# A change to a kernel

A Trainium2 kernel in raw Bass. Each change is traced through the code before it is run; then its result is given, and at the end why.

## The inputs

The reference program's inputs, by name, type and shape:

~~~text
x: float32 [8, 256, 1024]
ctx_4096: float32 [8, 256, 1024]
L0_xattn_Wq: float32 [1024, 1024]
L0_xattn_bq: float32 [1024]
L0_xattn_Wk: float32 [1024, 1024]
L0_xattn_bk: float32 [1024]
L0_ffn_qweight: int32 [128, 1024]
L0_ffn_qzeros: int32 [8, 128]
L0_ffn_scales: float32 [8, 1024]
L0_ffn_bias: float32 [1024]
L0_ffn_g_idx: int32 [1024]
~~~

## The kernel

This version passes the check below. Parts that the changes do not touch are left out, as marked.

~~~python
from contextlib import ExitStack
import concourse.bass as bass
from concourse import mybir
ALU = mybir.AluOpType
ACT = mybir.ActivationFunctionType
AX_X = mybir.AxisListType.X
F32 = mybir.dt.float32
F32R = mybir.dt.float32r
BF16 = mybir.dt.bfloat16
I32 = mybir.dt.int32
P = 128
HALF = 512
EPS = 1e-5
NIB = 4
MASK = (1 << NIB) - 1
QUADRANTS = (0, 32, 64)
def wait(eng, sem, events):
    if not (isinstance(events, int) and events <= 0):
        eng.wait_ge(sem, events)
class Count:
    def __init__(self, sem, start=0):
        self.sem, self.start = sem, start
    def wait(self, eng, events):
        if isinstance(events, int) and events <= 0:
            return
        eng.wait_ge(self.sem, events + self.start)
class Order:
    def __init__(self, eng, sem):
        self.eng, self.sem, self.base, self.k = eng, sem, 0, 0
    def link(self, ins):
        ins.then_inc(self.sem, 1)
        self.k += 1
        self.eng.wait_ge(self.sem, self.base + self.k)
# ... lines 34 to 36 left out
    def enter(self, turn, per_turn):
        self.start, self.per_turn = self.base + self.k, per_turn
        self.base, self.k = self.start + turn * per_turn, 0
    def leave(self, turns):
        assert self.k == self.per_turn, (self.k, self.per_turn)
        self.base, self.k = self.start + turns * self.per_turn, 0
def xattn_ffn_kernel(nc, x, ctx, Wq, bq, Wk, bk, qweight, qzeros, scales, bias, g_idx, out):
    B, S, D = x.shape
    G = scales.shape[0]
    assert ctx.shape == x.shape and S == 2 * P and D == 2 * HALF and bq.shape[0] == D
    NB = D // P
    QT = S // P
# ... lines 49 to 52 left out
    x_rows = x.rearrange("b (t p) d -> b p t d", p=P)
# ... lines 54 to 59 left out
    with ExitStack() as stack:
        def sb(name, shape, dt):
            return stack.enter_context(nc.sbuf_tensor(name, shape, dt))
        def sem(name):
            return stack.enter_context(nc.semaphore(name))
        started = []
        def count(name, start):
            started.append(Count(sem(name), start))
# ... lines 68 to 79 stand in the diff
        cn_hi, cn_lo = part(6, QT), part(7, QT)
        yT_hi = [shared[:, (2 * i) * D:(2 * i + 1) * D] for i in range(2)]
        yT_lo = [shared[:, (2 * i + 1) * D:(2 * i + 2) * D] for i in range(2)]
        wf = sb("wf", [P, NB, D], F32)
        xin = sb("xin", [P, QT, D], F32)
        cin = sb("cin", [P, QT, D], F32)
        xres = sb("xres", [P, QT, D], F32)
        prob = sb("prob", [P, QT, S], F32)
        wq_pt = sb("wq_pt", [P, 2 * D], F32R)
        wq_hi = wq_pt[:, 0:D].rearrange("p (c i) -> p c i", c=NB)
        wq_lo = wq_pt[:, D:2 * D].rearrange("p (c i) -> p c i", c=NB)
# ... lines 91 to 109 stand in the diff
        bsum = sb("bsum", [P, 2], F32)
        stats = sb("stats", [P, QT, 2, 6], F32)
        mv = sb("mv", [P, QT, 2], F32)
        rstd = sb("rstd", [P, QT], F32)
        power = sb("power", [P, QT], F32)
        cnew = sb("cnew", [P, QT], F32)
        ccur = sb("ccur", [P, QT], F32)
# ... lines 117 to 119 left out
        esum = sb("esum", [P, QT], F32)
        rsum = sb("rsum", [P, QT], F32)
        ones2 = sb("ones2", [P, 2], F32)
        bank = [stack.enter_context(nc.psum_tensor(f"bank{i}", [P, HALF], F32)) for i in range(8)]
        s_small = sem("small_loaded")
        s_tab = [sem(f"table_loaded{i}") for i in range(3)]
        s_const = sem("constants_made")
        s_wkl = [sem(f"wk_loaded{i}") for i in range(4)]
# ... lines 128 to 139 stand in the diff
        s_sc, s_eb, s_e = sem("scored"), sem("exp_bias"), sem("exp_done")
        s_ptr, s_phi, s_plo = sem("prob_transposed"), sem("pT_hi_done"), sem("pT_lo_done")
# ... lines 142 to 148 stand in the diff
        s_ytr, s_yhi, s_ylo = sem("yn_transposed"), sem("yT_hi_done"), count("yT_lo_done", 1)
        s_ff, s_o = count("ffn_summed", 1), count("out_done", 4)
# ... lines 151 to 153 left out
        wk_stage = [cin[:, 0, :], cin[:, 1, :], xin[:, 0, :], xin[:, 1, :]]
        wq_stage = [xres[:, i, :].rearrange("p (c i) -> p c i", c=NB) for i in range(2)]
# ... lines 156 to 166 stand in the diff
        block = stack.enter_context(nc.Block())
        NU = NB // 2
# ... lines 169 to 173 left out
            return v.rearrange("p a n -> p (a n)")
        @block.sync
# ... lines 176 to 201 stand in the diff
                load_wq(b + 2, slot)
# ... lines 203 to 205 left out
            def load_x(b):
                wait(sp, s_xtr, NU * b)
                wait(sp, s_dot, b)
                sp.dma_start(xin[:, :, :], x_rows[b]).then_inc(s_xl, 16)
            def batch(b, ahead=2):
# ... lines 211 to 220 left out
                if not (isinstance(b, int) and b == 0):
                    s_x1.wait(sp, 4 * b)
                    sp.dma_start(x1_batches[b - 1], xres[:, :, :]).then_inc(s_x1st.sem, 16)
                if ahead >= 1:
# ... lines 225 to 231 stand in the diff
                batch(b)
            batch(B - 2, ahead=1)
            batch(B - 1, ahead=0)
            sp.wait_ge(s_cnlo, 4 * B)
# ... lines 236 to 258 left out
        def _(pool):
            order = Order(pool, s_pool)
            order.link(pool.memset(ident[:, :], 0.0))
# ... lines 262 to 267 stand in the diff
            pool.memset(zz[:, :], 0.0).then_inc(s_const, 1)
# ... lines 269 to 271 left out
            pool.sem_inc(s_const, 1)
            def rsqrt(n, stat, var, done, made):
                pool.wait_ge(stat, n)
# ... lines 275 to 286 stand in the diff
                for h in range(2 * QT):
                    kt, cols = h // 2, slice(h % 2 * HALF, (h % 2 + 1) * HALF)
                    pool.wait_ge(s_cnhi, QT * b + kt + 1)
# ... lines 290 to 297 left out
            def tile_rsqrt(t):
                rsqrt(t + 1, s_ystat, mv[:, 0, 1:2], s_yrstd, rstd[:, 0:1])
# ... lines 300 to 308 stand in the diff
            tile_rsqrt(1)
# ... lines 310 to 319 left out
        @block.scalar
# ... lines 321 to 348 stand in the diff
            proj(LOOP_M, 0)
            proj(LOOP_M, 1, last=True)
            def x_hi(b, u):
                act.wait_ge(s_xtr, NU * b + u + 1)
                wait(act, s_t, NB * (b - 1) + 2 * u + 2)
                copy(flat(xT_hi[:, blocks(u), :]), bank[5][:, :]).then_inc(s_xhi, 1)
            def c_hi(b, u):
# ... lines 356 to 366 stand in the diff
                copy(pT_hi.rearrange("p k q -> p (k q)"), bank[4][:, :]).then_inc(s_phi, 1)
            def exps(b):
                act.wait_ge(s_eb, b + 1)
                wait(act, s_ptr, b)
                s_x1.wait(act, 4 * b)
# ... lines 372 to 380 stand in the diff
                        x_hi(b + 1, x_unit_after[i])
# ... lines 382 to 384 left out
                if first:
                    act.wait_ge(s_cons, 2)
                for j in range(NB):
                    act.activation(tT_hi[:, j, :], bank[j // 2][:, j % 2 * S:(j % 2 + 1) * S], ACT.Identity,
# ... lines 389 to 394 stand in the diff
                    copy(cn_hi[:, kt, :], cin[:, kt, :]).then_inc(s_cnhi, 1)
                exps(b)
            batch(0)
            with act.Fori(1, B - 2) as b:
# ... lines 399 to 415 stand in the diff
            for j in range(UNROLL - 1):
                y_hi(UNROLL * LOOP_F + j + 1, (j + 1) % 2)
        @block.vector
        def _(dve):
            order = Order(dve, s_dve)
            def low(out_, full, hi, done):
                return dve.tensor_tensor(out_, full, hi.bitcast(F32), ALU.subtract).then_inc(done, 1)
            def wq_split(b, slot, h):
                cs = slice(4 * h, 4 * h + 4)
                dve.wait_ge(s_wqhi, 2 * b + h + 1)
# ... lines 426 to 441 stand in the diff
            order.link(dve.tensor_tensor(gid_f, gid_f, gid_i, ALU.add))
            order.link(dve.tensor_scalar(gid[:, :], gid_f, 0.0, float(G - 1), ALU.max, ALU.min))
            dve.wait_ge(s_tab[2], 32)
# ... lines 445 to 448 left out
            dve.tensor_scalar(zz[0:G, :], qz_n, 2.0, 0.5, ALU.add, ALU.mult).then_inc(s_tbl, 1)
            gid_t = gid[:, :].rearrange("g (q t) -> g t q", t=PACK)
# ... lines 451 to 493 stand in the diff
                order.link(ins)
                dve.tensor_scalar(mv[:, :, 1], mv[:, :, 1], EPS, None, ALU.add).then_inc(s_stat, 1)
# ... lines 496 to 513 stand in the diff
            def c_lo(b, u):
                dve.wait_ge(s_chi, NU * b + u + 1)
                low(flat(cT_lo[:, blocks(u), :]), bank[6][:, :], flat(cT_hi[:, blocks(u), :]), s_clo)
            def p_lo(b):
                dve.wait_ge(s_phi, b + 1)
                low(pT_lo.rearrange("p k q -> p (k q)"), bank[4][:, :], pT_hi.rearrange("p k q -> p (k q)"), s_plo)
# ... lines 520 to 534 stand in the diff
                order.link(dve.tensor_tensor(nmax[:, :], rmax[:, :], ccur[:, :], ALU.add))
# ... lines 536 to 549 stand in the diff
                    ins = dve.bn_stats(stats[:, 0, h, :], y_slot[j][:, h * HALF:(h + 1) * HALF])
                order.link_apart(ins, s_pass)
                order.link(dve.bn_aggr(mv[:, 0, :], stats[:, 0, :, :].rearrange("p h s -> p (h s)")))
                dve.tensor_scalar(mv[:, 0, 1:2], mv[:, 0, 1:2], EPS, None, ALU.add).then_inc(s_ystat, 1)
            def y_apply(t, j):
                dve.wait_ge(s_yrstd, t + 1)
                wait(dve, s_ytr, 2 * (t - 1))
                dve.tensor_scalar(yn_slot[j % 2].rearrange("p (t q) -> p q t", t=PACK),
                                  y_slot[j].rearrange("p (q t) -> p q t", t=PACK), mv[:, 0, 0:1], rstd[:, 0:1],
# ... lines 559 to 614 stand in the diff
            def tile(k, j, ahead=2):
# ... lines 616 to 635 left out
        def _(pe):
            def three(out_, a_hi, a_lo, b_hi, b_lo, start, stop):
                pe.matmul(out_, a_hi, b_hi, start=start, stop=False, skip_group_check=True)
                pe.matmul(out_, a_hi, b_lo, start=False, stop=False, skip_group_check=True)
# ... lines 640 to 713 stand in the diff
                        o, f = i * S + t * P, (2 * u + i) * P
                        ins = pe.transpose(bank[6][:, o:o + P], cin[:, t, f:f + P], ident[:, :])
                ins.then_inc(s_ctr, 1)
            def p_tr(b):
                pe.wait_ge(s_e, QT * (b + 1))
                for kt in range(QT):
                    for q in range(QT):
                        o = kt * S + q * P
                        ins = pe.transpose(bank[4][:, o:o + P], prob[:, q, kt * P:(kt + 1) * P], ident[:, :])
                ins.then_inc(s_ptr, 1)
# ... lines 724 to 744 stand in the diff
                        qs = slice(q * P, (q + 1) * P)
# ... lines 746 to 755 stand in the diff
                for i in range(NB):
                    pe.wait_ge(s_xlo, NU * b + i // 2 + 1)
                    for j in range(NB):
                        js = slice(j * P, (j + 1) * P)
# ... lines 760 to 771 stand in the diff
                    pv(b - 1)
# ... lines 773 to 778 left out
            def y_tr(t, par):
                pe.wait_ge(s_yn, t + 1)
# ... lines 781 to 793 stand in the diff
                    cols = slice(h * HALF, (h + 1) * HALF)
                    s_o.wait(pe, 2 * (t - 2) + h + 1)
                    for n in range(NB):
# ... lines 797 to 803 stand in the diff
                    ins.then_inc(s_ff.sem, 1)
                    if h == 0 and ahead:
                        if j == 0 and not isinstance(k, int):
                            s_x1.wait(pe, 4 * B)
# ... lines 808 to 828 left out
~~~

## The check

Each version is built for the chip and then run in the instruction-level simulator with its race detector on. The run must end, and the outputs must be finite and agree with the reference within bounds. A version can fail by a data race, a semaphore race, a deadlock, NaN or inf, wrong values, a read of memory that it has not written, or a refusal by the build. The simulator fills memory that was never written with NaN and refuses most reads of bytes that still belong to an earlier tile.

## Change 1, to the kernel above

~~~diff
--- before.py
+++ after.py
@@ -68,12 +68,14 @@
             return started[-1]
         proj_hi = sb("proj_hi", [P, NB, D], F32R)
         proj_lo = sb("proj_lo", [P, NB, D], F32R)
-        shared = sb("shared", [P, 16 * D], F32R)
+        DW = D + 2
+        SEG = DW // 3
+        shared = sb("shared", [P, 2 * NB * DW], F32R)
         def part(n, *dims):
             v = shared[:, n * 2 * D:(n + 1) * 2 * D]
             return v.rearrange("p (a n) -> p a n", a=dims[0])
-        wk_hi = shared[:, 0:NB * D].rearrange("p (c j) -> p c j", c=NB)
-        wk_lo = shared[:, NB * D:2 * NB * D].rearrange("p (c j) -> p c j", c=NB)
+        wk_hi = shared[:, 0:NB * DW].rearrange("p (c j) -> p c j", c=NB)
+        wk_lo = shared[:, NB * DW:2 * NB * DW].rearrange("p (c j) -> p c j", c=NB)
         xT_hi, xT_lo = part(0, NB), part(1, NB)
         tT_hi, tT_lo = part(2, NB), part(3, NB)
         cT_hi, cT_lo = part(4, NB), part(5, NB)
@@ -91,19 +93,21 @@
         pT_hi = wq_pt[:, 0:QT * S].rearrange("p (k q) -> p k q", k=QT)
         pT_lo = wq_pt[:, D:D + QT * S].rearrange("p (k q) -> p k q", k=QT)
         wrow = sb("wrow", [P, D], F32)
-        packed = wrow[:, :].bitcast(I32)
-        nibble = prob[:, :, :].rearrange("p a b -> p (a b)").bitcast(I32)
+        packed = wf[:, NB - 1, :].bitcast(I32)
+        junk = wf[:, NB - 2, :]
+        x_first = wf[:, 0:QT, :]
+        urow = wf[0:2, 3, :]
         KT = QUADRANTS[-1] + G
         gid = sb("gid", [KT, D], BF16)
-        s3_all = sb("s3", [P, D], BF16)
-        s3 = s3_all[0:KT, :]
+        s3 = sb("s3", [KT, D], BF16)
         zz = sb("zz", [KT, D], BF16)
         onehot = sb("onehot", [KT, P], BF16)
         ident = sb("ident", [P, P], F32)
         pid = sb("pid", [KT, 1], F32)
         pidi = sb("pidi", [KT, 1], I32)
         bcols = sb("bcols", [P, 2, NB], F32)
-        bhl = sb("bhl", [P, 2, NB, 2], F32R)
+        bhl_wide = sb("bhl", [P, 2 * NB + P - 2], F32R)
+        bhl = bhl_wide[:, 0:2 * NB].rearrange("p (c two) -> p c two", two=2)
         ucol = sb("ucol", [P, NB], F32)
         wcol = sb("wcol", [P, NB], F32)
         bb = sb("bb", [P, NB], F32)
@@ -128,12 +132,12 @@
         s_wkhi, s_wklo = sem("wk_hi"), sem("wk_lo")
         s_wql = [sem(f"wq_loaded{i}") for i in range(2)]
         s_wqhi, s_wqlo, s_wqused = sem("wq_hi"), sem("wq_lo"), sem("wq_used")
-        s_m, s_mhi, s_mlo = sem("proj_summed"), sem("proj_hi_done"), count("proj_lo_done", 4)
-        s_wcol = count("wcol_done", 2)
+        s_m, s_mhi, s_mlo = sem("proj_summed"), sem("proj_hi_done"), count("proj_lo_done", 6)
+        s_wcol, s_urow, s_ucol = sem("wcol_done"), sem("urow_copied"), sem("ucol_summed")
         s_bhl, s_tbl, s_oh = sem("bias_parts"), sem("tables_made"), sem("onehot_made")
         s_g, s_w = sem("gathered"), count("weights_half_made", 1)
         s_u, s_wr, s_wrow, s_cons = sem("u_summed"), sem("wrow_summed"), sem("wrow_copied"), sem("u_beta_done")
-        s_xl, s_stat, s_rstd, s_xn = sem("x_loaded"), sem("ln_stats"), sem("ln_rstd"), sem("xn_done")
+        s_x0, s_xl, s_stat, s_rstd, s_xn = sem("first_x_loaded"), sem("x_loaded"), sem("ln_stats"), sem("ln_rstd"), sem("xn_done")
         s_xtr, s_xhi, s_xlo = sem("xn_transposed"), sem("xT_hi_done"), sem("xT_lo_done")
         s_cl, s_ctr, s_chi, s_clo = sem("ctx_loaded"), sem("ctx_transposed"), sem("cT_hi_done"), sem("cT_lo_done")
         s_t, s_thi, s_tlo = sem("t_step"), sem("tT_hi_done"), sem("tT_lo_done")
@@ -142,7 +146,7 @@
         s_cnhi, s_cnlo = sem("cn_hi_done"), sem("cn_lo_done")
         s_pv, s_x1, s_xrl, s_x1st = count("pv_summed", 1), count("x1_done", 1), sem("xres_loaded"), count("x1_stored", 1)
         s_dot = sem("row_terms")
-        s_whi, s_wlo, s_wlo2 = sem("w_hi_done"), sem("w_lo_first_half"), sem("w_lo_second_half")
+        s_whi, s_wlo = [[sem(f"w_{n}_done{i}") for i in range(2)] for n in ("hi", "lo")]
         s_yl = [sem(f"x1_loaded{i}") for i in range(4)]
         s_bias = sem("bias_loaded")
         s_ystat, s_yrstd, s_yn, s_yb = sem("y_stats"), sem("y_rstd"), sem("yn_done"), sem("x1_plus_bias")
@@ -156,11 +160,14 @@
         y_slot = [xin[:, 0, :], xin[:, 1, :], cin[:, 0, :], cin[:, 1, :]]
         yn_slot = [wrow[:, :], xres[:, 0, :]]
         bias_rows = xres[:, 1, :]
-        gid_i = wf[0:KT, 7, :].bitcast(I32)
-        gid_f = wf[0:KT, 6, :]
+        y_bank = [[bank[5], bank[6]], [bank[7], bank[4]]]
+        def pv_bank(g, last):
+            return bank[7] if g % 2 == 0 else bank[3 if last else 6]
+        gid_i = wf[0:KT, 4, :].bitcast(I32)
+        gid_f = wf[0:KT, 3, :]
         sc_f = wf[0:KT, 5, :]
-        qz = wf[0:G, 3, 0:P].bitcast(I32)
-        qz_n = wf[0:G, 2, :].bitcast(I32)
+        qz = wf[0:G, 2, 0:P].bitcast(I32)
+        qz_n = wf[0:G, 6, :].bitcast(I32)
         LOOP_M = NB // 2 - 1
         UNROLL = 4
         LOOP_F = TILES // UNROLL - 1
@@ -176,26 +183,27 @@
         def _(sp):
             for c in started:
                 sp.sem_inc(c.sem, c.start)
-            for r, row in enumerate((bq, bk)):
-                sp.dma_start(bcols[:, r, :], row.rearrange("(p c) -> p c", c=NB)).then_inc(s_small, 16)
             def load_wq(b, slot):
                 sp.dma_start(wq_stage[slot], wq_rows[:, :, bass.ds(b * P, P)]).then_inc(s_wql[slot], 16)
             load_wq(0, 0)
             for c in range(NB):
+                if c == 1:
+                    for r, row in enumerate((bq, bk)):
+                        sp.dma_start(bcols[:, r, :], row.rearrange("(p c) -> p c", c=NB)).then_inc(s_small, 16)
                 if c >= 4:
                     sp.wait_ge(s_wklo, c - 3)
                 sp.dma_start(wk_stage[c % 4], wk_rows[:, c, :]).then_inc(s_wkl[c % 4], 16)
-                if c == 3:
-                    load_wq(1, 1)
-                    sp.wait_ge(s_const, 5)
-                    for q in QUADRANTS:
-                        sp.dma_start(gid_i[q:q + G, :], g_idx.rearrange("(o n) -> o n", o=1).broadcast_to([G, D])
-                                     ).then_inc(s_tab[0], 16)
-                        sp.dma_start(sc_f[q:q + G, :], scales).then_inc(s_tab[1], 16)
-                    sp.dma_start(qz, qzeros).then_inc(s_tab[2], 16)
-                    sp.dma_start(packed, qweight).then_inc(s_tab[2], 16)
+            load_wq(1, 1)
+            sp.wait_ge(s_const, 6)
+            for q in QUADRANTS:
+                sp.dma_start(gid_i[q:q + G, :], g_idx.rearrange("(o n) -> o n", o=1).broadcast_to([G, D])
+                             ).then_inc(s_tab[0], 16)
+                sp.dma_start(sc_f[q:q + G, :], scales).then_inc(s_tab[1], 16)
+            sp.dma_start(qz, qzeros).then_inc(s_tab[2], 16)
+            sp.dma_start(packed, qweight).then_inc(s_tab[2], 16)
+            sp.dma_start(x_first, x_rows[0]).then_inc(s_x0, 16)
             sp.wait_ge(s_wklo, NB)
-            sp.dma_start(xin[:, :, :], x_rows[0]).then_inc(s_xl, 16)
+            sp.dma_start(xin[:, :, :], x_rows[1]).then_inc(s_xl, 16)
             sp.dma_start(cin[:, :, :], ctx_rows[0]).then_inc(s_cl, 16)
             def wq_turn(b, slot):
                 sp.wait_ge(s_wqlo, 2 * b + 2)
@@ -225,7 +233,6 @@
                     sp.wait_ge(s_cnlo, 4 * b + 4)
                     sp.wait_ge(s_ctr, NU * b + NU)
                     sp.dma_start(cin[:, :, :], ctx_rows[b + 1]).then_inc(s_cl, 16)
-            load_x(1)
             sp.wait_ge(s_wqlo, 2 * NB)
             batch(0)
             with sp.Fori(1, B - 2) as b:
@@ -262,6 +269,7 @@
             pool.affine_select(out=ident[:, :], in_=ident[:, :], compare_op=ALU.not_equal, fill=1.0,
                                base=0, pattern=[[-1, P]], channel_multiplier=1).then_inc(s_const, 1)
             pool.memset(power[:, :], -0.5).then_inc(s_const, 1)
+            pool.memset(bhl_wide[:, 2 * NB:].bitcast(F32), 0.0).then_inc(s_const, 1)
             pool.memset(ones2[:, :], 1.0).then_inc(s_const, 1)
             pool.memset(gid_i, 0).then_inc(s_const, 1)
             pool.memset(sc_f, 0.0).then_inc(s_const, 1)
@@ -275,12 +283,12 @@
                 pool.tensor_tensor(made, var, power[:, 0:made.shape[1]], ALU.pow).then_inc(done, 1)
             pool.wait_ge(s_tab[1], 16 * len(QUADRANTS))
             order.link(pool.tensor_tensor(sc_f, sc_f, sc_f, ALU.add))
-            order.link(pool.tensor_copy(s3, sc_f))
+            order.link(pool.tensor_copy(s3[:, :], sc_f))
             for lo, hi in ((32, 64), (64, KT), (64, KT)):
                 order.link(pool.tensor_tensor(sc_f[lo:hi, :], sc_f[lo:hi, :], s3[lo:hi, :], ALU.subtract))
                 order.link(pool.tensor_copy(s3[lo:hi, :], sc_f[lo:hi, :]))
             pool.sem_inc(s_tbl, 1)
-            pool.wait_ge(s_const, 6)
+            pool.wait_ge(s_const, 7)
             rsqrt(1, s_stat, mv[:, :, 1], s_rstd, rstd[:, :])
             rsqrt(2, s_stat, mv[:, :, 1], s_rstd, rstd[:, :])
             def batch(b, ahead=2):
@@ -300,9 +308,9 @@
             tile_rsqrt(0)
             batch(B - 1, ahead=0)
             for t in range(NB // 2, NB):
-                pool.wait_ge(s_whi, t + 1)
+                pool.wait_ge(s_whi[1], t - 3)
                 pool.tensor_tensor(proj_lo[:, t, :], wf[:, t, :], proj_hi[:, t, :].bitcast(F32),
-                                   ALU.subtract).then_inc(s_wlo2, 1)
+                                   ALU.subtract).then_inc(s_wlo[1], 1)
             def add_bias(t, j):
                 pool.wait_ge(s_yn, t + 1)
                 pool.tensor_tensor(y_slot[j], y_slot[j], bias_rows, ALU.add).then_inc(s_yb, 1)
@@ -321,28 +329,33 @@
         def _(act):
             def copy(out_, in_):
                 return act.activation(out_, in_, ACT.Copy)
-            act.wait_ge(s_small, 32)
-            copy(bhl[:, :, :, 0], bcols[:, :, :]).then_inc(s_bhl, 1)
             def wq_split(b, slot, n_loaded, h, first=False):
                 cs = slice(4 * h, 4 * h + 4)
                 if h == 0:
                     act.wait_ge(s_wql[slot], n_loaded)
                 if not first:
-                    act.wait_ge(s_wqused, 2 * b - 1 + h)
+                    act.wait_ge(*((s_wqused, b) if h == 0 else (s_m, 3 * b)))
                 copy(wq_hi[:, cs, :], wq_stage[slot][:, cs, :]).then_inc(s_wqhi, 1)
             wq_split(0, 0, 16, 0, first=True)
-            wq_split(0, 0, 16, 1, first=True)
             for c in range(NB):
+                if c == 1:
+                    wq_split(0, 0, 16, 1, first=True)
+                if c == 3:
+                    act.wait_ge(s_small, 32)
+                    copy(bhl[:, :, 0], bcols[:, 0, :]).then_inc(s_bhl, 1)
+                    for i in range(2):
+                        copy(wk_hi[:, :, D + i], bcols[:, 1, :]).then_inc(s_bhl, 1)
                 act.wait_ge(s_wkl[c % 4], 16 * (c // 4 + 1))
-                copy(wk_hi[:, c, :], wk_stage[c % 4]).then_inc(s_wkhi, 1)
+                copy(wk_hi[:, c, 0:D], wk_stage[c % 4]).then_inc(s_wkhi, 1)
             def proj(k, par, last=False):
                 b = 2 * k + par
                 for h in range(2):
                     if not last:
                         wq_split(b + 1, 1 - par, 16 * (k + 1 + par), h)
-                for h in range(2):
-                    act.wait_ge(s_m, 2 * b + h + 1)
-                    copy(proj_hi[:, b, h * HALF:(h + 1) * HALF], bank[2 * par + h][:, :]).then_inc(s_mhi, 1)
+                for n in range(3):
+                    act.wait_ge(s_m, 3 * b + n + 1)
+                    cols = slice(n * SEG, min((n + 1) * SEG, D))
+                    copy(proj_hi[:, b, cols], bank[3 * par + n][:, 0:cols.stop - cols.start]).then_inc(s_mhi, 1)
             with act.Fori(0, LOOP_M) as k:
                 proj(k, 0)
                 proj(k, 1)
@@ -356,11 +369,17 @@
                 act.wait_ge(s_ctr, NU * b + u + 1)
                 wait(act, s_sc, b)
                 copy(flat(cT_hi[:, blocks(u), :]), bank[6][:, :]).then_inc(s_chi, 1)
-            act.wait_ge(s_wr, 1)
-            copy(wrow[:, 0:HALF], bank[0][:, :]).then_inc(s_wrow, 1)
-            copy(wrow[:, HALF:D], bank[1][:, :]).then_inc(s_wrow, 1)
-            for u in range(NU):
-                x_hi(0, u)
+            x_hi(0, 0)
+            act.wait_ge(s_u, 1)
+            for h in range(2):
+                copy(urow[:, h * HALF:(h + 1) * HALF], bank[6 + h][0:2, :]).then_inc(s_urow, 1)
+            def first_after(i):
+                if i < 3:
+                    x_hi(0, i + 1)
+                if i == 0:
+                    for h in range(2):
+                        act.wait_ge(s_wr, h + 1)
+                        copy(wrow[:, h * HALF:(h + 1) * HALF], bank[4 + 3 * h][:, :]).then_inc(s_wrow, 1)
             def p_hi(b):
                 act.wait_ge(s_ptr, b + 1)
                 s_pv.wait(act, 4 * b)
@@ -372,9 +391,14 @@
                 for q in range(QT):
                     act.activation(prob[:, q, :], bank[4][:, q * S:(q + 1) * S], ACT.Exp, bias=ebias[:, q:q + 1],
                                    scale=SCALE, accum_out=esum[:, q:q + 1]).then_inc(s_e, 1)
+            def w_hi(t):
+                s_w.wait(act, 2 * t + 2)
+                copy(proj_hi[:, t, :], wf[:, t, :]).then_inc(s_whi[t // 4], 1)
             def batch(b, ahead=2):
                 first = isinstance(b, int) and b == 0
                 for i in range(NB):
+                    if first:
+                        first_after(i)
                     if i == 1 and not first:
                         p_hi(b - 1)
                     if ahead and i in x_unit_after:
@@ -389,6 +413,9 @@
                                    bias=ucol[:, j:j + 1]).then_inc(s_thi, 1)
                 if ahead:
                     x_hi(b + 1, NU - 1)
+                if not ahead:
+                    for t in range(NB // 2, NB):
+                        w_hi(t)
                 s_pv.wait(act, 4 * b)
                 act.wait_ge(s_cl, 16 * (b + 1))
                 for kt in range(QT):
@@ -399,17 +426,16 @@
                 batch(b)
             batch(B - 2, ahead=1)
             batch(B - 1, ahead=0)
-            for t in range(NB):
-                copy(proj_hi[:, t, :], wf[:, t, :]).then_inc(s_whi, 1)
-                if t == 1:
-                    p_hi(B - 1)
             def y_hi(t, par):
                 for h in range(2):
                     act.wait_ge(s_ytr, 2 * t + h + 1)
                     s_ff.wait(act, 2 * (t - 1))
-                    copy(yT_hi[par][:, h * HALF:(h + 1) * HALF], bank[4 + 2 * par + h][:, :]).then_inc(s_yhi, 1)
-            s_pv.wait(act, 4 * B)
+                    copy(yT_hi[par][:, h * HALF:(h + 1) * HALF], y_bank[par][h][:, :]).then_inc(s_yhi, 1)
+            w_hi(0)
             y_hi(0, 0)
+            p_hi(B - 1)
+            for t in range(1, NB // 2):
+                w_hi(t)
             with act.Fori(0, LOOP_F) as k:
                 for j in range(UNROLL):
                     y_hi(UNROLL * k + j + 1, (j + 1) % 2)
@@ -426,16 +452,20 @@
                 low(wq_lo[:, cs, :], wq_stage[slot][:, cs, :], wq_hi[:, cs, :], s_wqlo)
             def wk_split(c):
                 dve.wait_ge(s_wkhi, c + 1)
-                low(wk_lo[:, c, :], wk_stage[c % 4], wk_hi[:, c, :], s_wklo)
-            dve.wait_ge(s_bhl, 1)
-            low(bhl[:, :, :, 1], bcols[:, :, :], bhl[:, :, :, 0], s_bhl)
+                low(wk_lo[:, c, 0:D], wk_stage[c % 4], wk_hi[:, c, 0:D], s_wklo)
             wq_split(0, 0, 0)
-            wq_split(0, 0, 1)
             for c in range(NB):
+                if c == 1:
+                    wq_split(0, 0, 1)
+                if c == 4:
+                    dve.wait_ge(s_bhl, 3)
+                    low(bhl[:, :, 1], bcols[:, 0, :], bhl[:, :, 0], s_bhl)
+                    for i in range(2):
+                        low(wk_lo[:, :, D + i], bcols[:, 1, :], wk_hi[:, :, D + i], s_bhl)
                 wk_split(c)
             order.link(dve.tensor_tensor(bb[:, :], bcols[:, 0, :], bcols[:, 1, :], ALU.mult))
             dve.tensor_reduce(bsum[:, 0:1], bb[:, :], AX_X, ALU.add).then_inc(s_cons, 1)
-            dve.wait_ge(s_const, 7)
+            dve.wait_ge(s_const, 8)
             order.link(dve.tensor_copy(pid[:, :], pidi[:, :]))
             dve.wait_ge(s_tab[0], 16 * len(QUADRANTS))
             order.link(dve.tensor_scalar(gid_f, gid_i, 0.0, float(G), ALU.is_lt, ALU.mult))
@@ -451,43 +481,43 @@
             def pick(t):
                 wait(dve, s_g, 2 * t)
                 dve.tensor_scalar(onehot[:, :], gid_t[:, t, :], pid[:, 0:1], None, ALU.is_equal).then_inc(s_oh, 1)
-            pick(0)
-            def weights(t, par, h):
+                if isinstance(t, int) and t == 0:
+                    dve.wait_ge(s_xtr, NU)
+                order.link(dve.tensor_single_scalar(wf[:, t, :].bitcast(I32), packed, MASK, ALU.bitwise_and))
+                if not isinstance(t, int) or t < NB - 1:
+                    order.link(dve.tensor_single_scalar(packed, packed, NIB, ALU.logical_shift_right))
+            def weights(t, h):
                 cols = slice(h * HALF, (h + 1) * HALF)
-                order.link(dve.tensor_scalar(nibble, packed[:, cols], NIB * par, MASK,
-                                             ALU.logical_shift_right, ALU.bitwise_and))
                 dve.wait_ge(s_g, 2 * t + h + 1)
-                order.link(dve.scalar_tensor_tensor(out=wf[:, t, cols], in0=nibble, scalar=0.0, in1=bank[4][:, :],
-                                                    op0=ALU.not_equal, op1=ALU.subtract))
-                dve.tensor_tensor(wf[:, t, cols], wf[:, t, cols], bank[5][:, :], ALU.mult).then_inc(s_w.sem, 1)
+                order.link(dve.scalar_tensor_tensor(out=wf[:, t, cols], in0=wf[:, t, cols].bitcast(I32), scalar=0.0,
+                                                    in1=bank[4][:, :], op0=ALU.not_equal, op1=ALU.subtract))
+                dve.tensor_tensor(wf[:, t, cols], wf[:, t, cols], bank[7][:, :], ALU.mult).then_inc(s_w.sem, 1)
             def proj(k, par, last=False):
                 b = 2 * k + par
-                weights(b, par, 0)
-                if not last:
-                    wq_split(b + 1, 1 - par, 0)
-                weights(b, par, 1)
-                if not last:
-                    pick(b + 1)
-                if par:
-                    order.link(dve.tensor_single_scalar(packed, packed, 2 * NIB, ALU.logical_shift_right))
-                if not last:
-                    wq_split(b + 1, 1 - par, 1)
                 for h in range(2):
-                    dve.wait_ge(s_mhi, 2 * b + h + 1)
-                    cols = slice(h * HALF, (h + 1) * HALF)
-                    low(proj_lo[:, b, cols], bank[2 * par + h][:, :], proj_hi[:, b, cols], s_mlo.sem)
-                dve.wait_ge(s_wqused, 2 * b + 2)
-                dve.tensor_reduce(wcol[:, bass.ds(b, 1)], bank[6 + par][:, 0:2], AX_X, ALU.add).then_inc(s_wcol.sem, 1)
+                    if not last:
+                        wq_split(b + 1, 1 - par, h)
+                for n in range(3):
+                    dve.wait_ge(s_mhi, 3 * b + n + 1)
+                    cols = slice(n * SEG, min((n + 1) * SEG, D))
+                    width = cols.stop - cols.start
+                    if n == 2:
+                        dve.tensor_copy(wcol[:, bass.ds(b, 1)], bank[3 * par + n][:, width:width + 1]).then_inc(s_wcol, 1)
+                    low(proj_lo[:, b, cols], bank[3 * par + n][:, 0:width], proj_hi[:, b, cols], s_mlo.sem)
             with dve.Fori(0, LOOP_M) as k:
-                order.enter(k, 9)
                 proj(k, 0)
                 proj(k, 1)
-            order.leave(LOOP_M)
+            def x_of(b):
+                return x_first if isinstance(b, int) and b == 0 else xin[:, :, :]
             def ln_stats(b):
-                dve.wait_ge(s_xl, 16 * (b + 1))
+                if isinstance(b, int) and b == 0:
+                    dve.wait_ge(s_x0, 16)
+                else:
+                    dve.wait_ge(s_xl, 16 * b)
+                src = x_of(b)
                 for t in range(QT):
                     for h in range(2):
-                        ins = dve.bn_stats(stats[:, t, h, :], xin[:, t, h * HALF:(h + 1) * HALF])
+                        ins = dve.bn_stats(stats[:, t, h, :], src[:, t, h * HALF:(h + 1) * HALF])
                 order.link_apart(ins, s_pass)
                 for t in range(QT):
                     ins = dve.bn_aggr(mv[:, t, :], stats[:, t, :, :].rearrange("p h s -> p (h s)"))
@@ -496,18 +526,14 @@
             def ln_apply(b):
                 dve.wait_ge(s_rstd, b + 1)
                 for t in range(QT):
-                    dve.tensor_scalar(xin[:, t, :], xin[:, t, :], mv[:, t, 0:1], rstd[:, t:t + 1],
+                    dve.tensor_scalar(x_of(b)[:, t, :], x_of(b)[:, t, :], mv[:, t, 0:1], rstd[:, t:t + 1],
                                       ALU.subtract, ALU.mult).then_inc(s_xn, 1)
             ln_stats(0)
+            ln_apply(0)
             proj(LOOP_M, 0)
-            ln_apply(0)
+            ln_stats(1)
+            ln_apply(1)
             proj(LOOP_M, 1, last=True)
-            dve.wait_ge(s_u, 1)
-            dve.tensor_reduce(ucol[:, :], bank[6][:, 16:32].rearrange("p (j two) -> p j two", two=2),
-                              AX_X, ALU.add).then_inc(s_cons, 1)
-            dve.wait_ge(s_wr, 1)
-            dve.tensor_copy(bsum[:, 1:2], bank[2][:, 0:1]).then_inc(s_cons, 1)
-            dve.wait_ge(s_cons, 3)
             def x_lo(b, u):
                 dve.wait_ge(s_xhi, NU * b + u + 1)
                 low(flat(xT_lo[:, blocks(u), :]), bank[5][:, :], flat(xT_hi[:, blocks(u), :]), s_xlo)
@@ -520,15 +546,21 @@
             def row_terms(b):
                 dve.wait_ge(s_xn, QT * (b + 1))
                 for t in range(QT):
-                    order.link(dve.tensor_tensor_reduce(s3_all[:, :], xin[:, t, :], wrow[:, :], 1.0, 0.0,
+                    order.link(dve.tensor_tensor_reduce(junk, x_of(b)[:, t, :], wrow[:, :], 1.0, 0.0,
                                                         ALU.mult, ALU.add, cnew[:, t:t + 1]))
                 dve.sem_inc(s_dot, 1)
-            for u in range(NU):
-                x_lo(0, u)
-            dve.wait_ge(s_wrow, 2)
-            row_terms(0)
-            ln_stats(1)
-            ln_apply(1)
+            x_lo(0, 0)
+            def first_after(i):
+                if i < 3:
+                    x_lo(0, i + 1)
+                if i == 1:
+                    dve.wait_ge(s_ucol, 1)
+                    dve.tensor_copy(ucol[:, :], bank[6][:, 0:2 * NB].rearrange("p (j two) -> p j two", two=2)[:, :, 0]
+                                    ).then_inc(s_cons, 1)
+                    dve.tensor_copy(bsum[:, 1:2], bank[6][:, 2 * NB:2 * NB + 1]).then_inc(s_cons, 1)
+                    dve.wait_ge(s_cons, 3)
+                    dve.wait_ge(s_wrow, 2)
+                    row_terms(0)
             def softmax_bias(b):
                 dve.wait_ge(s_sc, b + 1)
                 order.link(dve.tensor_reduce(rmax[:, :], bank[4][:, :].rearrange("p (q s) -> p q s", q=QT), AX_X, ALU.max))
@@ -536,14 +568,15 @@
                 order.link(dve.tensor_scalar(nmax[:, :], nmax[:, :], -SCALE, None, ALU.mult))
                 dve.scalar_tensor_tensor(out=ebias[:, :], in0=ccur[:, :], scalar=SCALE, in1=nmax[:, :],
                                          op0=ALU.mult, op1=ALU.add).then_inc(s_eb, 1)
-            def residual(b, first=None):
-                order.link(dve.reciprocal(rsum[:, :], esum[:, :]))
-                dve.wait_ge(s_xrl, 16 * (b + 1))
-                for g in range(4):
-                    q, cols = g // 2, slice(g % 2 * HALF, (g % 2 + 1) * HALF)
-                    s_pv.wait(dve, 4 * b + g + 1)
-                    dve.scalar_tensor_tensor(out=xres[:, q, cols], in0=bank[7 - g % 2][:, :], scalar=rsum[:, q:q + 1],
-                                             in1=xres[:, q, cols], op0=ALU.mult, op1=ALU.add).then_inc(s_x1.sem, 1)
+            def residual(b, g, last=False):
+                if g == 0:
+                    dve.wait_ge(s_e, QT * (b + 1))
+                    order.link(dve.reciprocal(rsum[:, :], esum[:, :]))
+                    dve.wait_ge(s_xrl, 16 * (b + 1))
+                q, cols = g // 2, slice(g % 2 * HALF, (g % 2 + 1) * HALF)
+                s_pv.wait(dve, 4 * b + g + 1)
+                dve.scalar_tensor_tensor(out=xres[:, q, cols], in0=pv_bank(g, last)[:, :], scalar=rsum[:, q:q + 1],
+                                         in1=xres[:, q, cols], op0=ALU.mult, op1=ALU.add).then_inc(s_x1.sem, 1)
             def y_stats(t, j, turn):
                 dve.wait_ge(s_yl[j], 16 * (turn + 1))
                 for h in range(2):
@@ -559,56 +592,69 @@
                                   ALU.subtract, ALU.mult).then_inc(s_yn, 1)
             def batch(b, ahead=2):
                 first = isinstance(b, int) and b == 0
-                wait(dve, s_eb, b)
-                order.link(dve.tensor_scalar(ccur[:, :], cnew[:, :], bsum[:, 1:2], None, ALU.add))
+                def current_terms():
+                    wait(dve, s_eb, b)
+                    order.link(dve.tensor_scalar(ccur[:, :], cnew[:, :], bsum[:, 1:2], None, ALU.add))
+                if not first:
+                    current_terms()
+                    if ahead:
+                        row_terms(b + 1)
                 for i in range(NB):
+                    if first:
+                        first_after(i)
+                        if i == 1:
+                            current_terms()
+                            row_terms(1)
                     if i == 1 and not first:
                         p_lo(b - 1)
                     if ahead and i in x_unit_after:
                         x_lo(b + 1, x_unit_after[i])
-                    if i == 2 and ahead:
-                        row_terms(b + 1)
                     if i == 2 and not ahead:
                         y_stats(0, 0, 0)
                         y_apply(0, 0)
                     if i in c_unit_after:
                         c_lo(b, c_unit_after[i])
+                    if i == 3:
+                        pick(b)
+                    if i in (4, 6):
+                        weights(b, (i - 4) // 2)
                 for j in range(NB):
                     dve.wait_ge(s_thi, NB * b + 2 * (j // 2) + 2)
                     dve.scalar_tensor_tensor(out=tT_lo[:, j, :], in0=bank[j // 2][:, j % 2 * S:(j % 2 + 1) * S],
                                              scalar=ucol[:, j:j + 1], in1=tT_hi[:, j, :].bitcast(F32),
                                              op0=ALU.add, op1=ALU.subtract).then_inc(s_tlo, 1)
+                    if not first and j in (3, 5, 7):
+                        residual(b - 1, (j - 3) // 2)
                 if ahead:
                     x_lo(b + 1, NU - 1)
                 if not first:
-                    dve.wait_ge(s_e, QT * b)
-                    residual(b - 1)
+                    residual(b - 1, 3)
                 if ahead == 2:
                     ln_stats(b + 2)
                     ln_apply(b + 2)
                 softmax_bias(b)
             batch(0)
             with dve.Fori(1, B - 2) as b:
-                order.enter(b - 1, 9)
+                order.enter(b - 1, 13)
                 batch(b)
             order.leave(B - 3)
             batch(B - 2, ahead=1)
             batch(B - 1, ahead=0)
             def w_lo(t):
-                dve.wait_ge(s_whi, t + 1)
-                low(proj_lo[:, t, :], wf[:, t, :], proj_hi[:, t, :], s_wlo)
+                dve.wait_ge(s_whi[0], t + 1)
+                low(proj_lo[:, t, :], wf[:, t, :], proj_hi[:, t, :], s_wlo[0])
             def y_lo(t, par):
                 for h in range(2):
                     dve.wait_ge(s_yhi, 2 * t + h + 1)
                     cols = slice(h * HALF, (h + 1) * HALF)
-                    low(yT_lo[par][:, cols], bank[4 + 2 * par + h][:, :], yT_hi[par][:, cols], s_ylo.sem)
+                    low(yT_lo[par][:, cols], y_bank[par][h][:, :], yT_hi[par][:, cols], s_ylo.sem)
             w_lo(0)
+            y_lo(0, 0)
             p_lo(B - 1)
             for t in range(1, NB // 2):
                 w_lo(t)
-            dve.wait_ge(s_e, QT * B)
-            residual(B - 1)
-            y_lo(0, 0)
+            for g in range(4):
+                residual(B - 1, g, last=True)
             y_stats(1, 1, 0)
             s_x1st.wait(dve, 16 * B)
             y_apply(1, 1)
@@ -640,74 +686,84 @@
                 return pe.matmul(out_, a_lo, b_hi, start=False, stop=stop, skip_group_check=True)
             def gather(t, h):
                 cols = slice(h * HALF, (h + 1) * HALF)
+                if isinstance(t, int) and t == 0 and h == 0:
+                    pe.wait_ge(s_tbl, 2)
+                    pe.wait_ge(s_wrow, 2)
                 if h == 0:
                     pe.wait_ge(s_oh, t + 1)
+                    wait(pe, s_plo, t)
+                    s_x1.wait(pe, 4 * (t - 1))
                 s_w.wait(pe, 2 * t + h)
                 pe.matmul(bank[4][:, :], onehot[:, :], zz[:, cols], start=True, stop=True)
-                pe.matmul(bank[5][:, :], onehot[:, :], s3[:, cols], start=True, stop=True).then_inc(s_g, 1)
-            pe.wait_ge(s_bhl, 2)
+                pe.matmul(bank[7][:, :], onehot[:, :], s3[:, cols], start=True, stop=True).then_inc(s_g, 1)
             def proj(k, par):
                 b = 2 * k + par
-                for h in range(2):
-                    s_mlo.wait(pe, 2 * (b - 2) + h + 1)
                 for c in range(NB):
                     if c % 4 == 0:
                         pe.wait_ge(s_wqlo, 2 * b + c // 4 + 1)
                     pe.wait_ge(s_wklo, c + 1)
                     if c == 4:
-                        pe.wait_ge(s_tbl, 2)
-                        gather(b, 0)
-                    for h in range(2):
-                        cols = slice(h * HALF, (h + 1) * HALF)
-                        ins = three(bank[2 * par + h][:, :], wq_hi[:, c, :], wq_lo[:, c, :],
+                        pe.wait_ge(s_bhl, 6)
+                    for n in range(3):
+                        cols = slice(n * SEG, (n + 1) * SEG)
+                        if c == 0:
+                            s_mlo.wait(pe, 3 * (b - 2) + n + 1)
+                        ins = three(bank[3 * par + n][:, 0:SEG], wq_hi[:, c, :], wq_lo[:, c, :],
                                     wk_hi[:, c, cols], wk_lo[:, c, cols], c == 0, c == NB - 1)
                         if c == NB - 1:
                             ins.then_inc(s_m, 1)
-                    if c == 0:
-                        s_wcol.wait(pe, b - 1)
-                    wsum = bank[6 + par][:, 0:2]
-                    pe.matmul(wsum, wq_hi[:, c, :], bhl[:, 1, c, :], start=c == 0, stop=False, skip_group_check=True)
-                    ins = pe.matmul(wsum, wq_lo[:, c, :], bhl[:, 1, c, :], start=False, stop=c == NB - 1,
-                                    skip_group_check=True)
-                    if c % 4 == 3:
-                        ins.then_inc(s_wqused, 1)
-                gather(b, 1)
+                        elif c == 3 and n == 2:
+                            ins.then_inc(s_wqused, 1)
             with pe.Fori(0, LOOP_M) as k:
                 proj(k, 0)
                 proj(k, 1)
             proj(LOOP_M, 0)
             proj(LOOP_M, 1)
-            s_wcol.wait(pe, NB - 1)
-            for j in range(NB):
+            pe.wait_ge(s_const, 7)
+            for h in range(2):
                 for c in range(NB):
-                    o = bank[6][:, 16 + 2 * j:18 + 2 * j]
-                    pe.matmul(o, wk_hi[:, c, j * P:(j + 1) * P], bhl[:, 0, c, :], start=c == 0, stop=False,
+                    pair = bhl_wide[:, 2 * c:2 * c + P]
+                    cols = slice(h * HALF, (h + 1) * HALF)
+                    pe.matmul(bank[6 + h][:, :], pair, wk_hi[:, c, cols], start=c == 0, stop=False,
                               skip_group_check=True)
-                    ins = pe.matmul(o, wk_lo[:, c, j * P:(j + 1) * P], bhl[:, 0, c, :], start=False, stop=c == NB - 1,
+                    ins = pe.matmul(bank[6 + h][:, :], pair, wk_lo[:, c, cols], start=False, stop=c == NB - 1,
                                     skip_group_check=True)
             ins.then_inc(s_u, 1)
-            pe.wait_ge(s_const, 6)
-            s_wcol.wait(pe, NB)
-            pe.wait_ge(s_cons, 1)
-            s_mlo.wait(pe, 2 * NB)
-            for i in range(NB):
-                pe.matmul(bank[i // 4][:, i % 4 * P:(i % 4 + 1) * P], wcol[:, i:i + 1].broadcast_to([P, P]), ident[:, :],
-                          start=True, stop=True)
-            pe.matmul(bank[2][:, 0:2], bsum[:, 0:1].broadcast_to([P, P]), ones2[:, :], start=True, stop=True)\
-                .then_inc(s_wr, 1)
+            def first_after(i):
+                if i < 3:
+                    x_tr(0, i + 1)
+                if i == 0:
+                    pe.wait_ge(s_const, 7)
+                    pe.wait_ge(s_wcol, NB)
+                    pe.wait_ge(s_cons, 1)
+                    pe.wait_ge(s_urow, 2)
+                    for n in range(NB):
+                        ins = pe.matmul(bank[4 + 3 * (n // 4)][:, n % 4 * P:(n % 4 + 1) * P],
+                                        wcol[:, n:n + 1].broadcast_to([P, P]), ident[:, :], start=True, stop=True)
+                        if n % 4 == 3:
+                            ins.then_inc(s_wr, 1)
+                    for n in range(NB):
+                        pe.matmul(bank[6][:, 2 * n:2 * n + 2], urow[:, n * P:(n + 1) * P], ones2[0:2, :],
+                                  start=True, stop=True)
+                    pe.matmul(bank[6][:, 2 * NB:2 * NB + 2], bsum[:, 0:1].broadcast_to([P, P]), ones2[:, :],
+                              start=True, stop=True).then_inc(s_ucol, 1)
             def x_tr(b, u):
+                src = x_first if isinstance(b, int) and b == 0 else xin
                 if u == 0:
                     pe.wait_ge(s_xn, QT * (b + 1))
+                    if isinstance(b, int) and b == 0:
+                        s_mlo.wait(pe, 3 * NB)
                 wait(pe, s_xlo, NU * b + u)
                 for i in range(2):
                     for t in range(QT):
                         o, f = i * S + t * P, (2 * u + i) * P
-                        ins = pe.transpose(bank[5][:, o:o + P], xin[:, t, f:f + P], ident[:, :])
+                        ins = pe.transpose(bank[5][:, o:o + P], src[:, t, f:f + P], ident[:, :])
                 ins.then_inc(s_xtr, 1)
             def c_tr(b, u):
                 if u == 0:
                     pe.wait_ge(s_cl, 16 * (b + 1))
                     s_x1.wait(pe, 4 * (b - 1))
+                    pe.wait_ge(s_cons, 3)
                 wait(pe, s_clo, NU * b + u)
                 for i in range(2):
                     for t in range(QT):
@@ -724,21 +780,19 @@
             def pv(b, last=False):
                 pe.wait_ge(s_plo, b + 1)
                 pe.wait_ge(s_cnlo, 4 * (b + 1))
+                s_w.wait(pe, 2 * NB if last else 2 * b + 4)
                 for g in range(4):
                     q, cols = g // 2, slice(g % 2 * HALF, (g % 2 + 1) * HALF)
-                    if g == 1:
-                        pe.wait_ge(s_clo, NU * (b + 2) if not last else NU * B)
-                    if g >= 2:
-                        s_x1.wait(pe, 4 * b + g - 1)
-                    elif g == 0:
-                        s_x1.wait(pe, 4 * b)
+                    if g == 1 and not last:
+                        pe.wait_ge(s_clo, NU * (b + 2))
+                    s_x1.wait(pe, 4 * b + g - 1)
                     for kt in range(QT):
-                        ins = three(bank[7 - g % 2][:, :], pT_hi[:, kt, q * P:(q + 1) * P], pT_lo[:, kt, q * P:(q + 1) * P],
+                        ins = three(pv_bank(g, last)[:, :], pT_hi[:, kt, q * P:(q + 1) * P], pT_lo[:, kt, q * P:(q + 1) * P],
                                     cn_hi[:, kt, cols], cn_lo[:, kt, cols], kt == 0, kt == QT - 1)
                     ins.then_inc(s_pv.sem, 1)
             def scores(b):
                 pe.wait_ge(s_clo, NU * (b + 1))
-                wait(pe, s_plo, b)
+                s_w.wait(pe, 2 * b + 2)
                 for j in range(NB):
                     pe.wait_ge(s_tlo, NB * b + j + 1)
                     for q in range(QT):
@@ -746,10 +800,7 @@
                         ins = three(bank[4][:, q * S:(q + 1) * S], tT_hi[:, j, qs], tT_lo[:, j, qs],
                                     cT_hi[:, j, :], cT_lo[:, j, :], j == 0 and q == 0, j == NB - 1)
                 ins.then_inc(s_sc, 1)
-            for u in range(NU):
-                x_tr(0, u)
-            pe.wait_ge(s_cons, 3)
-            pe.wait_ge(s_wrow, 2)
+            x_tr(0, 0)
             def batch(b, ahead=2):
                 first = isinstance(b, int) and b == 0
                 wait(pe, s_tlo, NB * b)
@@ -760,12 +811,16 @@
                         ins = three(bank[j // 2][:, j % 2 * S:(j % 2 + 1) * S], proj_hi[:, i, js], proj_lo[:, i, js],
                                     xT_hi[:, i, :], xT_lo[:, i, :], i == 0 and j % 2 == 0, i == NB - 1)
                     ins.then_inc(s_t, 1)
+                    if first:
+                        first_after(i)
                     if i == 1 and not first:
                         p_tr(b - 1)
                     if ahead and i in x_unit_after:
                         x_tr(b + 1, x_unit_after[i])
                     if i in c_unit_after:
                         c_tr(b, c_unit_after[i])
+                    if i in (4, 6):
+                        gather(b, (i - 4) // 2)
                 if ahead:
                     x_tr(b + 1, NU - 1)
                 if not first:
@@ -781,13 +836,13 @@
                 s_ylo.wait(pe, 2 * (t - 1))
                 for h in range(2):
                     for n in range(4):
-                        ins = pe.transpose(bank[4 + 2 * par + h][:, n * P:(n + 1) * P],
+                        ins = pe.transpose(y_bank[par][h][:, n * P:(n + 1) * P],
                                            yn_slot[par][:, (4 * h + n) * P:(4 * h + n + 1) * P], ident[:, :])
                     ins.then_inc(s_ytr, 1)
+            s_x1.wait(pe, 4 * (B - 1))
+            y_tr(0, 0)
             p_tr(B - 1)
             pv(B - 1, last=True)
-            pe.wait_ge(s_plo, B)
-            y_tr(0, 0)
             def ffn(k, j, ahead=True):
                 t, par = UNROLL * k + j, j % 2
                 for h in range(2):
@@ -797,7 +852,7 @@
                         if h == 0 and n % 4 == 0:
                             s_ylo.wait(pe, 2 * t + n // 4 + 1)
                         if h == 0 and j == 0:
-                            pe.wait_ge(*((s_wlo, n + 1) if n < NB // 2 else (s_wlo2, n + 1 - NB // 2)))
+                            pe.wait_ge(s_wlo[n // 4], n % 4 + 1)
                         ns = slice(n * P, (n + 1) * P)
                         ins = three(bank[2 * par + h][:, :], yT_hi[par][:, ns], yT_lo[par][:, ns],
                                     proj_hi[:, n, cols], proj_lo[:, n, cols], n == 0, n == NB - 1)
~~~

### Trace

1. Hunks in order.
- `shared` grows to 2·NB·DW. With D=1024, DW=1026 and SEG=342, `wk_hi` and `wk_lo` rows get two extra columns, D and D+1.
- `packed` moves to wf row 7, `junk` to row 6, `x_first` to rows 0-1, `urow` to row 3 (partitions 0:2). `nibble` goes. `bhl_wide` is [P,142] with `bhl` its first 16 columns.
- Semaphores: `s_mlo` start 6, `s_wcol` plain, new `s_urow`, `s_ucol`, `s_x0`; `s_whi`/`s_wlo` become pairs.
- Banks: new `y_bank` and `pv_bank`; table staging rows of wf are rearranged.
- SP: bias rows load after wk chunk 0, tables after the wk loop, x of batch 0 into `x_first`, x of batch 1 into `xin`.
- Pool: one more constant memset; `s_const` thresholds 6, 7, 8; second weight half uses `s_whi[1]`.
- ACT: bias parts are made at c == 3, proj copies run in three segments, `urow` is copied, `w_hi` is spread out.
- DVE: bias low parts at c == 4; segmented lows; `wcol` from column 340; weights move into the batches; residual is split by g.
- PE: three segments per chunk on banks 3·par+n, `s_bhl` wait moved, u sum on banks 6 and 7, gathers into banks 4 and 7.

2. Space, in bytes per partition. proj_hi and proj_lo are 65536, shared is 16416·4 = 65664, wf 32768, xin, cin and xres 24576, prob 2048, wq_pt 8192, wrow 4096, and gid, s3, zz 6144. That is 209024. onehot 256, ident 512, bhl 568, bcols 64 and the visible small tiles of roughly 400 bring it to about 210850. The Trainium skill's SBUF page gives about 208 KiB usable, 212992. Some small tiles are unseen, but the visible growth is 128+440 bytes, so roughly 2 KB stays free.

3. Shapes of the segments. n=0 covers 0:342, n=1 covers 342:684, n=2 covers 684:1026. Each output is 342 fp32 words, inside one bank of 512. For n=2 `cols.stop` is 1024, so width is 340, and `bank[...][:, 340:341]` is product column 1024, the bk column. The arithmetic of `wcol` is right, provided columns 1024 and 1025 hold bk whenever PE reads them.

4. Who writes those columns? ACT: at c == 3, after `act.wait_ge(s_small, 32)`, `copy(wk_hi[:, :, D + i], bcols[:, 1, :]).then_inc(s_bhl, 1)` for all eight chunks. The ordinary split writes only `wk_hi[:, c, 0:D]`. DVE: at c == 4, after `dve.wait_ge(s_bhl, 3)`, it writes `wk_lo[:, :, D + i]`. The total reaches 3+3 = 6. ACT makes the first three and DVE the last three, so the meaning of both thresholds is unambiguous.

5. When does PE read them? Trace `proj(0, 0)` with k=0, b=0. At c=0: `pe.wait_ge(s_wqlo, 1)`, then `pe.wait_ge(s_wklo, 1)`. No `s_bhl` wait runs, because that stands under `if c == 4`. `s_mlo.wait` for n=2 asks for -3+6 = 3, met by the 6 that SP adds. Then `three(...)` reads `wk_hi[:, 0, 684:1026]` and `wk_lo[:, 0, 684:1026]`, extra columns included. The old `pe.wait_ge(s_bhl, 2)` ahead of proj is removed.

6. Does another wait cover it? `s_wklo` = 1 comes from DVE's `wk_split(0)`, which waits for `s_wkhi` = 1, ACT's copy of chunk 0. ACT has yet to do wq half 1, chunk 1, chunk 2 and then the bias copies. `s_wqlo` = 1 comes from DVE's first half, earlier still. At c=1, 2, 3 PE needs `s_wklo` 2, 3, 4. Even `s_wklo` = 4 follows ACT's c=3 copy, but DVE writes the low columns only afterwards, at its c == 4. So `wk_lo[:, 0:4, D:D+2]` is unordered with PE at every one of the first four chunks, and `wk_hi` at chunks 0 to 2. No printed line closes this. In the other direction, ACT and DVE wait for nothing from PE before these writes.

7. What is met there? On the likely timing PE reaches n=2 of chunk 0 after six short matmuls, while ACT still has several 1024-column copies and a DMA ahead. The columns would then still be unwritten. Either way, the read and the write have no edge between them. From b=1 on, the c == 4 wait of b=0 has passed and the reads are good.

8. wq buffer reuse. ACT half 0 of block b waits for `s_wqused` ≥ b, incremented by the last matmul at c=3, n=2, so chunks 0-3 are read. Half 1 waits for `s_m` ≥ 3b, which is the third segment of block b-1. For b=1 these are 1 and 3; for b=7, 7 and 21. Sound.

9. The u sum. `pair` is `bhl_wide[:, 2c:2c+128]`; at c=7 it ends at 142, exactly the width. The tail is zeroed by Pool, and PE waits `s_const` 7. Rows 0 and 1 carry the hi and lo parts of bq; ones2 adds them. Banks 6 and 7 are unused by proj (0-5). `urow` shares wf row 3 with `gid_f`; DVE finishes that with `order.link` before any `s_mlo` that PE needed for proj(2). Ordered.

10. wf rows under live data. `x_first` rows 0-1: `pick(0)` waits `s_xtr` ≥ 4, and `row_terms(0)` precedes it on DVE with links. `junk`, row 6: in batch 6 `row_terms(7)` runs before `pick(6)`, if B is 8. `packed`, row 7: at t=7 it is masked in place and not shifted.

11. Order count per turn: current_terms 1, row_terms 2, pick 2, weights 2, residual 1, softmax 3. That is 11, and `order.link(ins)` after bn_aggr plus `link_apart` gives 13 if the latter counts one; its body is left out. It agrees with `order.enter(b - 1, 13)`.

12. Banks in batches. gather(0,0) waits `s_wrow` 2 before banks 4 and 7. `scores` waits `s_w` 2b+2 before bank 4. `c_tr` waits `s_cons` 3 before bank 6. `pv` waits `s_w` 2b+4 before bank 7. No second fault appears.

13. Weighing. Step 6 is missing ordering on every schedule: PE reads bias columns of `wk_hi` and `wk_lo` in chunks 0-3 of the first proj, while ACT and DVE write them with no wait between. The race should be reported first; an unwritten read is the same fault's other face and could be what stops the run.

Verdict before the run: it fails with a data race (chance of passing: 4 in 100).

### Result

The version failed with a data race.

~~~text
RaceCondition: Single-core race (core 0)
WRITE(shared) without proper synchronization with prior op READ(shared) which is PE instruction #7, but this WRITE is only synchronized with PE instructions through #0.
Prior Instruction I-1885 :  PE Matmult wait:S[proj_lo_done]>=R[PE_tmp_1882] out=[dt.float32@bank2_set:[[512, 128], [1, 342]]] in=[dt.float32r@shared_set+684:[[16416, 128], [1, 342]], dt.float32r@wq_pt_set:[[2048, 128], [1, 128]]] start_tensor_calc=True stop_tensor_calc=False tile_size=(128, 128) tile_position=(0, 0) 
Current Instruction I-482 : ACT Activation out=[dt.float32r@shared_set+1024:[[16416, 128], [1026, 8]]] in=[dt.float32@bcols_set+8:[[16, 128], [1, 8]], 0, 1, 0] func=ActivationFunctionType.Copy  update:S[bias_parts]++1
~~~

## Trying a fix

Step 6 found it: the PE read at `shared+684`, width 342, into `bank2` is chunk 0, n == 2 of the first projection; the ACT write at `shared+1024`, step 1026, is the first `wk_hi` bias column. The `s_bhl` wait must precede chunk 0.

~~~diff
--- before.py
+++ after.py
@@ -703,5 +703,5 @@
                         pe.wait_ge(s_wqlo, 2 * b + c // 4 + 1)
                     pe.wait_ge(s_wklo, c + 1)
-                    if c == 4:
+                    if c == 0:
                         pe.wait_ge(s_bhl, 6)
                     for n in range(3):
~~~

Count 6 follows all three ACT and all three DVE bias writes, so every matmul of the projection sees both bias columns written. Those writes, and the DVE splits up to c == 4, wait for nothing from PE, so the earlier wait closes no cycle. Counts and space stay as they are. The remaining risk is a second fault in the rearranged batches or in left-out lines. Chance of passing: 84 in 100.

The patched version passed the check.

The run confirms the patch on this check; it was not run on a chip. It cures the fault: `s_bhl` 6 follows both `wk_hi` and both `wk_lo` column writes, and the loop reads them only after it. It gives up the overlap of block 0's chunks 0 to 3 with the bias work. Only n == 2 reads the columns, so the wait could stand there at c == 0 (not run).

## Why change 1 failed

The rule is that a semaphore wait must stand before the first read of what it guards; the Trainium skill's overview says that engines synchronize only through semaphores. Before the change `pe.wait_ge(s_bhl, 2)` stood before all of proj, and proj read no bias column inside wk. A chip would be harmed: PE could sum unset columns into `wcol` for block 0.

The trace in hindsight. The verdict before the first run was right. Steps 5 and 6 decided it: no `s_bhl` wait before c = 4, while `s_wklo` 1 covers neither bias write.

Step 13 is false in "bias columns of `wk_hi` and `wk_lo` in chunks 0-3": for `wk_hi` only chunks 0 to 2 are unordered, as step 6 had it, since `s_wklo` 4 follows ACT's c = 3 copies. Step 7 is false in "several 1024-column copies": after chunk 0 ACT has two (chunks 1 and 2) and one half of wq with 512 ahead of the bias copies.

Step 11 left `link_apart` open. The old `order.enter(b - 1, 9)` settles it: 1 + 2 + 3 + 1 + 1 leaves one for it, so 13 holds. The patched version settles step 2's unseen tiles: the space fits.

To carry over. When a side value is appended as extra columns to a matmul operand, move its wait to the first matmul whose slice includes those columns. Check that the chunk semaphores already waited on really follow the writes to the new columns.
